# A change to a kernel

A Trainium2 kernel in raw Bass. Each change is traced through the code before it is run; then its result is given, and at the end why.

## The inputs

From the reference program:

~~~python
kernel_name = 'mk_audio_tower_d1_tok_audfeat768_r4_d629cf'
~~~

The reference program's inputs, by name, type and shape:

~~~text
x: float32 [64, 375, 192]
L0_tok_w: float32 [192, 192]
L0_attn_w_qkv: float32 [576, 192]
L0_attn_b_qkv: float32 [576]
L0_attn_w_proj: float32 [192, 192]
L0_attn_b_proj: float32 [192]
L0_attn_sw_qkv: float32 [576]
L0_attn_sw_proj: float32 [192]
L0_attn_s_a1: float32 [1]
L0_attn_s_attn: float32 [1]
L0_attn_s_a2: float32 [1]
L0_attn_s_a3: float32 [1]
L0_ffn_scale: float32 [192]
L0_ffn_gate_w: float32 [16, 192]
L0_ffn_gate_b: float32 [16]
L0_ffn_w1: float32 [16, 192, 384]
L0_ffn_b1: float32 [16, 384]
L0_ffn_w2: float32 [16, 192, 192]
L0_ffn_b2: float32 [16, 192]
~~~

## The kernel

This version passes the check below. Parts that the changes do not touch are left out, as marked.

~~~python
from contextlib import ExitStack
import concourse.bass as bass
import numpy as np
from concourse import mybir
BATCH, SEQ, C = 64, 375, 192
TOK = (SEQ - 2) // 2 + 1
REST = TOK - 128
BLOCKS = BATCH // 2
HEADS, DH = 12, 16
EXPERTS, TOPK = 16, 4
PAD = 64 - REST
REST_ROWS = ((0, REST), (64 + PAD, 128))
COLS = 384
SLOT_COL = (0, 256, 128)
# ... lines 15 to 20 stand in the diff
SHARE = UNITS // 2
GW = UNITS * UW
W1COLS = TILES * 256 + EXPERTS
WSCALE = 64.0
# ... lines 25 to 27 left out
LIMIT, ALPHA = 7.0, 1.702
GLU_MAX = LIMIT / (1.0 + float(np.exp(-ALPHA * LIMIT)))
EPS = 1e-5
LOOP_FROM, LOOP_TO = 4, 30
LAST_BODY = BLOCKS + 2
def build(nc, a):
# ... lines 34 to 36 left out
    with ctx:
        def sb(name, shape, d):
            return ctx.enter_context(nc.sbuf_tensor(name, shape, d))
        class Signal:
            def __init__(self, name, per=1):
                self.sem, self.per = ctx.enter_context(nc.semaphore(name)), per
            def at(self, b, i=0):
                v = b * self.per + (i + 1)
                return (prep.sem, 1) if isinstance(v, int) and v <= 0 else (self.sem, v)
        def plain(eng):
            eng.sem_inc(taken.sem, 1)
        id16 = sb("id16", [128, 128], f16)
        id32 = sb("id32", [128, 128], f32)
        sel = sb("sel", [32, TILES * 128], f16)
# ... lines 51 to 57 left out
        w2 = sb("w2", [128, TILES, C], f32)
# ... lines 59 to 63 left out
        qbias = sb("qbias", [128, 6], f32)
        vrow = sb("vrow", [128, 2, C], f32)
        prow = sb("prow", [128, 2, C], f32)
        lnscale = sb("lnscale", [128, 2], f32)
# ... lines 68 to 73 stand in the diff
        th = sb("th", [128, 3, C], f32)
        h1 = [sb(f"h1{i}", [128, 3, C], f32) for i in range(2)]
        hres = sb("hres", [128, 3, C], f32)
        xn = th
        split = sb("split", [128, 3, 2 * C], f16)
        hi, lo_rest, lo_main = split[:, :, 0:C], split[:, :, C:256], split[:, :, 256:384]
        xT = sb("xT", [128, 3, COLS], f16)
# ... lines 81 to 84 left out
        qf = sb("qf", [128, COLS], f32)
        qr = sb("qr", [128, COLS], f16)
        qT = [sb(f"qT{i}", [128, 3, COLS], f16) for i in range(2)]
        kT = [sb(f"kT{i}", [128, 3, COLS], f16) for i in range(2)]
        vt = [sb(f"vt{i}", [128, 4, HEADS, 32], bf16) for i in range(2)]
        y = sb("y", [128, UNITS, UW], f32)
        flat16 = [sb(n, [128, GW], f16) for n in ("ai", "q1", "xq")]
        ai, q1, xq = (v[:].rearrange("p (u n) -> p u n", u=UNITS) for v in flat16)
        ee = sb("ee", [128, UNITS, UW], f32)
        f4 = q1[:].bitcast(u16)
        pat = sb("pat", [128, GW + 12], i16)
        rmax = sb("rmax", [128, UNITS], f32)
        nmax = sb("nmax", [128, UNITS], f32)
        rsum = sb("rsum", [128, UNITS], f32)
        rs4 = sb("rs4", [128, UNITS], f32)
        pt = [sb(f"pt{i}", [128, 288], f32) for i in range(2)]
        of = sb("of", [128, COLS], f32)
        orr = sb("orr", [128, COLS], f16)
        oT = sb("oT", [128, GROUPS, COLS], f16)
# ... lines 104 to 110 stand in the diff
        cvar = sb("cvar", [128, 4], f32)
        crstd = sb("crstd", [128, 4], f32)
        cvar2 = sb("cvar2", [128, 4], f32)
        crstd2 = sb("crstd2", [128, 4], f32)
        res = [sb(f"res{i}", [128, 3, C], f32) for i in range(2)]
        tT = [sb(f"tT{i}", [128, 4, COLS], f16) for i in range(2)]
# ... lines 117 to 124 left out
        gr = sb("gr", [128, 3, EXPERTS], f32)
        gs = sb("gs", [128, 4], f32)
        gsr = sb("gsr", [128, 4], f32)
        gw = sb("gw", [128, 3, 48], f32)
# ... lines 129 to 138 stand in the diff
        bst = ee[:].rearrange("p u n -> p (u n)")[:, 0:768]
        bs = ee[:].rearrange("p u n -> p (u n)")[:, 1408:2176]
        bh = ee[:].rearrange("p u n -> p (u n)")[:, 1024:1408].bitcast(f16)
        bank = [ctx.enter_context(nc.psum_tensor(f"bank{i}", [128, 512], f32)) for i in range(8)]
        B_SC, B_PT, B_AV, B_Y1, B_G, B_L, B_W, B_Y0 = bank
# ... lines 144 to 146 left out
        stored = Signal("stored")
# ... lines 148 to 162 left out
        a_xT_ps = Signal("a_xT_ps", 2)
# ... lines 164 to 170 left out
        b_sc_ps = Signal("b_sc_ps", 24)
        b_y = Signal("b_y", 24)
        b_dve = Signal("b_dve", 3 * 18)
        b_sq = Signal("b_sq", 3)
        b_t4 = Signal("b_t4", 3)
        b_t4_act = Signal("b_t4_act", 3)
        b_sub = Signal("b_sub", 3)
        v_pt_ps = Signal("v_pt_ps", 12)
        v_pt = Signal("v_pt", 12)
        v_av_ps = Signal("v_av_ps", 12)
        v_lin = Signal("v_lin", 3)
        v_rnd = Signal("v_rnd", 3)
# ... lines 183 to 189 left out
        c_tanh = Signal("c_tanh")
        c_wT_ps = Signal("c_wT_ps")
        c_wT = Signal("c_wT", 2)
        d_g_ps = Signal("d_g_ps", TILES)
# ... lines 194 to 204 stand in the diff
        def runs_a(k):
            return not isinstance(k, int) or 0 <= k + 1 < BLOCKS
        def runs(b):
            return not isinstance(b, int) or 0 <= b < BLOCKS
        def slot_cols(t2d, s):
            return t2d[:, SLOT_COL[s]:SLOT_COL[s] + 128]
        A_HD, A_H, A_STAT, A_AGG, A_VAR, A_XN = range(6)
        (B_CLIP, B_MAX, B_MCLIP, B_NEG, B_SUB, B_CLAMP, B_Q1, B_XQ, B_P2, B_R, B_E, B_S, B_S4, B_RS4, B_F4, B_T6,
         B_MASK, B_PAT) = range(18)
        NB = 18
# ... lines 215 to 218 left out
        def b_steps(k, t):
            g, s = t // 8 - 1, t % 8
            b = k
            if g < 0:
                b, g = k - 1, GROUPS - 1
            return [(b, g, s)] if runs(b) else []
        def v_steps(k, t):
            if t < 0:
                return []
            b, g, i = {0: (k - 1, 1, t), 1: (k - 1, 2, t - 8), 2: (k, 0, t - 16)}[t // 8]
            return [(b, g, i)] if i < GH and runs(b) else []
# ... lines 230 to 241 left out
        def _(sp):
            for dst, src in [
                (id16[:], a["id16"]), (id32[:], a["id32"]), (sel[:], a["sel"]),
# ... lines 245 to 251 left out
                (ee[:].rearrange("p u n -> p (u n)")[:, 0:576].rearrange("p (t f) -> p t f", t=3), a["wp"]),
                (prow[:, 0, :], a["sp_row"].to_broadcast([128, C])),
                (prow[:, 1, :], a["bp_row"].to_broadcast([128, C])),
                (lnscale[:], a["lnscale"]), (vmask[:], a["vmask"]), (b2[32:48, :], a["b2"]), (w2[:, :, :], a["w2"]),
                            ]:
                sp.dma_start(dst, src).then_inc(ld_const.sem, 16)
            def load_x(b):
                sp.wait_ge(*a_dve.at(b - 1, A_H))
                for i in range(2):
                    row = a["x"][b * 2 + i, :]
                    sp.dma_start(x[:, i, :], row[0:128 * 2 * C].rearrange("(n f) -> n f", f=2 * C)
                                 ).then_inc(x_loaded.sem, 16)
                    sp.dma_start(x[REST_ROWS[i][0]:REST_ROWS[i][1], 2, :],
# ... lines 265 to 271 stand in the diff
                                 ).then_inc(stored.sem, 16)
            sp.wait_ge(prep.sem, 1)
            load_x(0)
            def body(k, par):
                if isinstance(k, int) and k == 0:
                    sp.wait_ge(prep.sem, PREP_DONE)
                    for c in range(9):
                        if c:
                            sp.wait_ge(w_ready.sem, c)
                        n = 768 if c < 8 else EXPERTS
                        sp.dma_start(wst[:, :, 0:n], a["w1"][:, :, 768 * c:768 * c + n]).then_inc(w_loaded.sem, 16)
                        for r in (64, 96):
                            sp.dma_start(bst[r:r + 1, 0:n], a["b1"][:, 768 * c:768 * c + n]).then_inc(w_loaded.sem, 16)
                if runs(k + 2):
                    load_x(k + 2)
                if runs(k - 3):
                    store(k - 3)
            bodies(sp, body)
            sp.wait_ge(stored.sem, 64 * BLOCKS)
        def misc_jobs(k, t):
            jobs = []
            if runs(k + 1):
                A = {0: ("difT0", a_difT, 0), 1: ("difT1", a_difT, 1), 3: ("sc0", a_tanh, 0), 4: ("sc1", a_tanh, 1),
                     9: ("xT0", a_xT, 0), 10: ("xT1", a_xT, 1), 11: ("qk0", a_qk_lin, 0), 13: ("qk1", a_qk_lin, 1),
                     17: ("qk2", a_qk_lin, 2), 21: ("qk3", a_qk_lin, 3)}
                if t in A:
                    jobs.append((A[t][0], k + 1, A[t][1], A[t][2]))
            if runs(k):
                A2 = {2: ("v0", a_v_dve, 0), 5: ("v1", a_v_dve, 5), 6: ("qk4", a_qk_lin, 4), 8: ("qk5", a_qk_lin, 5)}
                if t in A2:
                    jobs.append((A2[t][0], k, A2[t][1], A2[t][2]))
            if runs(k - 1):
                Cs = {14: ("pr0", c_dve, C_PROJ0), 15: ("pr1", c_dve, C_PROJ1), 18: ("tT0", c_tT, 0),
                      19: ("tT1", c_tT, 2), 20: ("gate", c_dve, C_GATE), 22: ("wT", c_wT, 1)}
                if t in Cs:
                    jobs.append((Cs[t][0], k - 1, Cs[t][1], Cs[t][2]))
            return jobs
        @block.tensor
        def _(pe):
            mm = nc.tensor.matmul
            last_reader = [None]
            def claim_w(k):
                if last_reader[0] is not None:
                    sig, off, i = last_reader[0]
                    pe.wait_ge(*sig.at(k + off, i))
            def misc(k, par, name, b, bpar):
                if name in ("difT0", "difT1"):
                    if name == "difT0":
                        pe.wait_ge(*a_dif.at(b))
                    for s in range(3):
                        c0, n = (0, 128) if name == "difT0" else (128, 64)
# ... lines 323 to 332 left out
                elif name in ("xT0", "xT1", "tT0", "tT1"):
# ... lines 334 to 342 left out
                    last.then_inc((a_xT_ps if A else c_tT_ps).sem, 1)
# ... lines 344 to 363 left out
                elif name == "gate":
# ... lines 365 to 367 left out
                    for s in range(3):
                        for n, (j, w) in enumerate([(0, w1h0), (1, w1h0), (2, w1hR), (0, w1l0), (3, w1l5)]):
                            last = mm(B_W[:, 16 * s:16 * s + 16], slot_cols(t_[:, j, :], s), w[:, g0:g0 + EXPERTS],
                                      start=n == 0, stop=n == 4)
                    last.then_inc(c_gate_ps.sem, 1)
                elif name == "wT":
                    pe.wait_ge(*c_dve.at(b, C_LO32))
                    plain(pe)
                    for s in range(3):
                        last = nc.tensor.transpose(slot_cols(B_W[0:48, 0:COLS], s), gw[:, s, :], id32[:])
                    last.then_inc(c_wT_ps.sem, 1)
            def body(k, par):
                d, dp = k - 2, par
                for t in range(STEPS):
                    on_d = runs(d)
                    if on_d:
                        if t == 0:
                            pe.wait_ge(*c_tT.at(d, 2))
                            pe.wait_ge(*c_wT.at(d, 1))
                            if isinstance(k, int) and k == 2:
                                pe.wait_ge(w_ready.sem, 9)
                        T = tT[dp]
                        c0 = 768 * (t // 3) + 128 * (t % 3)
                        def products(ps, col):
                            for n, (j, w) in enumerate([(0, w1h0), (1, w1h0), (2, w1hR), (0, w1l0), (3, w1l5)]):
                                last = mm(ps[:, 0:COLS], w[:, col:col + 128], T[:, j, :], start=n == 0, stop=n == 4)
# ... lines 394 to 403 stand in the diff
                                   start=s != 1, stop=False, skip_group_check=True)
# ... lines 405 to 413 stand in the diff
                        Q, K = qT[par][r0:r0 + DH, h // 4, :], kT[par][r0:r0 + DH, h // 4, :]
                        pe.wait_ge(*a_qk.at(k, 2 * (h // 4) + 1))
                        pe.wait_ge(*b_y.at(k, t - 1))
                        if t % 2 == 0:
                            for b in range(2):
                                last = mm(B_SC[:, UW * b:UW * b + UW], Q[:, 256 * b:256 * b + 128],
                                          K[:, KEY_COL[b]:KEY_COL[b] + UW], start=True, stop=True)
                        else:
                            for b in range(2):
                                last = mm(B_SC[64 * b:64 * b + 64, 0:UW], Q[:, 128 + 64 * b:192 + 64 * b],
                                          K[:, KEY_COL[b]:KEY_COL[b] + UW], start=True, stop=True)
                        last.then_inc(b_sc_ps.sem, 1)
                    for bv, g, i in v_steps(k, t - 1):
                        vp = (par + (0 if t > 15 else 1)) % 2
                        V = vt[vp]
                        P = pt[i % 2][:].bitcast(bf16)
                        if i == 0:
                            pe.wait_ge(*v_lin.at(bv, g - 1))
                            pe.wait_ge(*a_v_dve.at(bv, 9))
                        pe.wait_ge(*v_pt.at(bv, 4 * g + i))
                        for b in range(2):
                            o = B_AV[32 * i:32 * i + 32, 192 * b:192 * b + 192]
                            mm(o, V[:, b, 4 * g + i, :], P[:, 192 * b:192 * b + 192], start=True, stop=False)
                            last = mm(o, V[:, 2 + b, 4 * g + i, :], P[:, 384:576],
                                      start=False, stop=True)
                        last.then_inc(v_av_ps.sem, 1)
                    for bv, g, i in v_steps(k, t):
                        pp = pat
                        ps = B_PT[:].bitcast(f16)
                        src = pp[:].bitcast(f16)
                        pe.wait_ge(*b_dve.at(bv, NB * g + B_PAT))
                        pe.wait_ge(*v_pt.at(bv, 4 * g + i - 1))
                        main, rest = (0, REST), (128, -PAD)
                        for n in range(2):
                            w0, q0 = (3 * i + n) * UW, 384 + 64 * n
# ... lines 449 to 452 left out
                        w0 = (3 * i + 2) * UW
                        nc.tensor.transpose(ps[:, 128:256], src[:, w0 + main[1]:w0 + main[1] + 128], id16[:])
                        nc.tensor.transpose(ps[:, 128:192], src[0:64, w0 + main[0]:w0 + main[0] + 128],
                                            id16[0:64, 0:64])
                        for n in range(2):
                            rows, q0 = slice(64 * n, 64 * n + 64), 512 - 128 * n
# ... lines 459 to 480 stand in the diff
            pe.wait_ge(prep.sem, PREP_DONE)
            pe.wait_ge(prep_act.sem, 1)
            bodies(pe, body)
        @block.scalar
        def _(sc):
            S = nc.scalar
            def body(k, par):
                d, dp = k - 2, par
# ... lines 489 to 534 stand in the diff
                            sc.wait_ge(*a_sc_ps.at(b - 1, 1))
                            S.copy(dT[:, 0, :], B_W[:, 0:COLS]).then_inc(a_difT.sem, 1)
                        elif name == "difT1":
                            sc.wait_ge(*a_difT_ps.at(b, 1))
                            S.copy(dT[0:64, 1, :], B_W[0:64, 0:COLS]).then_inc(a_difT.sem, 1)
                        elif name in ("sc0", "sc1"):
                            i = int(name[2])
                            sc.wait_ge(*a_sc_ps.at(b, i))
                            sc.wait_ge(*a_dve.at(b - 1, A_HD))
                            n = 2 - i
                            S.activation(th[:, 2 * i:2 * i + n, :],
                                         B_W[:, 0:192 * n].rearrange("p (s c) -> p s c", s=n), ACT.Tanh, scale=0.5
                                         ).then_inc(a_tanh.sem, 1)
                        elif name in ("xT0", "xT1"):
                            i = int(name[2])
                            sc.wait_ge(*a_xT_ps.at(b, i))
                            if i == 0:
                                sc.wait_ge(*a_qk_ps.at(b - 1, 5))
                            n = 2 - i
                            S.copy(xT[:, 2 * i:2 * i + n, :].bitcast(f32), B_W[:, 0:192 * n].rearrange(
                                "p (s c) -> p s c", s=n)).then_inc(a_xT.sem, 1)
                        elif name[:2] == "qk":
                            i = int(name[2])
                            sc.wait_ge(*a_qk_ps.at(b, i))
                            sc.wait_ge(*a_qk_rnd.at(b, i - 1))
                            c = (i % 2) * 3 + i // 2
                            S.activation(qf[:], B_W[:, 0:COLS], ACT.Identity, scale=qscale[:, c:c + 1],
                                         bias=qbias[:, c:c + 1]).then_inc(a_qk_lin.sem, 1)
                        elif name == "tT0":
                            sc.wait_ge(*c_tT_ps.at(b, 0))
                            cp = (par + 1) % 2
                            S.copy(tT[cp][:, 0:2, :].bitcast(f32), B_W[:, 0:384].rearrange("p (s c) -> p s c", s=2)
                                   ).then_inc(c_tT.sem, 1)
                        elif name == "tT1":
                            sc.wait_ge(*c_tT_ps.at(b, 1))
                            cp = (par + 1) % 2
                            S.copy(tT[cp][:, 2, :].bitcast(f32), B_W[:, 0:192]).then_inc(c_tT.sem, 1)
                            S.copy(tT[cp][0:64, 3, :].bitcast(f32), B_W[0:64, 0:192]).then_inc(c_tT.sem, 1)
                        elif name == "wT":
                            sc.wait_ge(*c_wT_ps.at(b))
# ... lines 575 to 580 stand in the diff
                        S.copy(hres[:], h1[(par + 1) % 2][:]).then_inc(a_keep.sem, 1)
                    if t == 21 and runs(k - 1):
                        sc.wait_ge(*c_dve.at(k - 1, C_D))
                        S.activation(gt[:], gd[:], ACT.Tanh, scale=0.5).then_inc(c_tanh.sem, 1)
            sc.wait_ge(prep.sem, PREP_DONE)
            S.copy(consts[:, 31:32], magic[:]).then_inc(prep_act.sem, 1)
            def with_weights(k, par):
                if isinstance(k, int) and k == 0:
                    for c in range(9):
                        n = 768 if c < 8 else EXPERTS
                        sc.wait_ge(w_high.sem, c + 1)
                        S.copy(w1h0[:, 768 * c:768 * c + n], wtmp[0][:, 0:n])
                        S.copy(w1hR[:, 768 * c:768 * c + n], wtmp[1][:, 0:n]).then_inc(prep_act.sem, 1)
                body(k, par)
            bodies(sc, with_weights)
        @block.gpsimd
        def _(pool):
# ... lines 598 to 605 stand in the diff
                        tile(k - 3, TILES - 1, par)
                    if t >= 1 and runs(k - 2):
                        tile(k - 2, t - 1, par)
                    if t == 0 and runs(k + 1):
                        if not (isinstance(k, int)):
                            pool.wait_ge(x_loaded.sem, (k + 2) * 64)
                        else:
                            pool.wait_ge(x_loaded.sem, min((k + 2) * 64, 64 * BLOCKS))
                        xb = x
# ... lines 615 to 620 stand in the diff
                        G.tensor_tensor(rstd[:, 0:3], vare[:, 0:3], negh[:, 0:3], ALU.pow).then_inc(a_rstd.sem, 1)
                    if t == 16 and runs(k - 1):
                        pool.wait_ge(*c_dve.at(k - 1, C_VAR))
                        G.tensor_tensor(crstd[:, 0:3], cvar[:, 0:3], negh[:, 0:3], ALU.pow).then_inc(c_rstd.sem, 1)
                        pool.wait_ge(*c_dve.at(k - 1, C_V2))
                        G.tensor_tensor(crstd2[:, 0:3], cvar2[:, 0:3], negh[:, 0:3], ALU.pow).then_inc(c_rstd.sem, 1)
                    for b, g, s in b_steps(k, t):
                        if s == 5:
                            pool.wait_ge(*b_dve.at(b, NB * g + B_RS4))
                            plain(pool)
                            for i in range(UNITS - SHARE):
                                last = G.tensor_scalar(ee[:, i, :], ee[:, i, :], rs4[:, i:i + 1], 1.0, ALU.mult, ALU.mult)
# ... lines 633 to 636 left out
        def _(ve):
# ... lines 638 to 643 left out
            for tl in (x, *h1, dT, xT, qT[0], qT[1], kT[0], kT[1], vt[0], vt[1], pat, tT[0], tT[1],
                       res[0], res[1], hres, gs, vare, rstd, cvar, crstd, cvar2, crstd2):
                V.memset(tl[:], 0.0)
            step(V.memset(magic[:], MAGIC))
            for tl in (tT[0], tT[1]):
                V.memset(tl[64:65, 3, :], 1.0)
# ... lines 650 to 655 stand in the diff
            s1, sa, s2, s3 = (scal[:, i:i + 1] for i in range(4))
            i1, ia, i2, i3 = (iscal[:, i:i + 1] for i in range(4))
            tmp, tmq, tmr, xf0, bf_, cf = (cc(i) for i in range(10, 16))
            def ts(out, in0, sc1, sc2, op0, op1=ALU.bypass):
                if op1 == ALU.bypass:
                    return V.tensor_scalar(out, in0, sc1, None, op0)
                return V.tensor_scalar(out, in0, sc1, sc2, op0, op1)
            def floor(out, src):
                step(ts(tmq, src, MAGIC, MAGIC, ALU.add, ALU.subtract))
# ... lines 665 to 667 left out
            step(V.tensor_tensor(cc(KAPPA), tmp, ia, ALU.mult))
            step(ts(tmp, ia, -0.6931, None, ALU.mult))
            floor(xf0, tmp)
            step(ts(cc(KX), xf0, -1.0, None, ALU.mult))
            step(ts(cc(CLAMP), xf0, 30.0, None, ALU.mult))
            step(V.reciprocal(tmp, cc(KX)))
            step(ts(cc(NINVX), tmp, -1.0, None, ALU.mult))
            step(ts(cc(Q1OFF), tmp, 0.5, HMAGIC - 0.5, ALU.mult, ALU.add))
# ... lines 676 to 715 left out
            def stage_a_pool(b, par, hp):
                ve.wait_ge(*a_tanh.at(b, 1))
                V.scalar_tensor_tensor(th[:], th[:], 1.0, dif[:], ALU.add, ALU.mult).then_inc(a_dve.sem, 1)
# ... lines 719 to 724 left out
                ts(vare[:, 0:3], mv[:, :, 1], EPS, None, ALU.add).then_inc(a_dve.sem, 1)
# ... lines 726 to 736 left out
            def round_qk(b, par, i):
# ... lines 738 to 740 left out
                ts(qr[:], qf[:], MAGIC, MAGIC, ALU.add, ALU.subtract).then_inc(a_qk_rnd.sem, 1)
                ve.wait_ge(*a_qk_rnd.at(b, i))
                if i < 2:
                    ve.wait_ge(*b_sc_ps.at(b - 2, 23))
                ts(dst, qr[:], 127.0, -128.0, ALU.min, ALU.max).then_inc(a_qk.sem, 1)
            def values(b, par, i):
# ... lines 747 to 749 left out
                if i == 0:
                    ve.wait_ge(*v_av_ps.at(b - 2, 11))
# ... lines 752 to 756 left out
                V.tensor_tensor(vf[:, 0:n, :], vf[:, 0:n, :], row(1), ALU.add).then_inc(a_v_dve.sem, 1)
                ve.wait_ge(*a_v_dve.at(b, 5 * i + 1))
                ts(vf[:, 0:n, :], vf[:, 0:n, :], MAGIC, MAGIC, ALU.add, ALU.subtract).then_inc(a_v_dve.sem, 1)
# ... lines 760 to 763 left out
                if i == 0:
                    ts(vt[par][:, 0:2, :, 0:DH], heads, 2.0**64, None, ALU.mult).then_inc(a_v_dve.sem, 1)
# ... lines 766 to 769 left out
            def softmax_part(b, g, s, par):
                yb, pp = y, pat
                sem = b_dve.sem
                if s == 0:
                    ve.wait_ge(*b_y.at(b, 8 * g + 7))
                    ts(ai[:], yb[:], MAGIC, -128.0, ALU.subtract, ALU.max).then_inc(sem, 1)
                    ve.wait_ge(*b_dve.at(b, NB * g + B_CLIP))
                    V.tensor_reduce(rmax[:], ai[:], AX.X, ALU.max).then_inc(sem, 1)
                    ve.wait_ge(*b_dve.at(b, NB * g + B_MAX))
                    ts(rmax[:], rmax[:], 127.0, None, ALU.min).then_inc(sem, 1)
                    ve.wait_ge(*b_dve.at(b, NB * g + B_MCLIP))
                    ts(nmax[:], rmax[:], -1.0, None, ALU.mult).then_inc(sem, 1)
# ... lines 782 to 785 left out
                elif s == 2:
                    ve.wait_ge(*b_dve.at(b, NB * g + B_SUB))
                    ve.wait_ge(*b_sub.at(b, g))
                    ts(ai[:], ai[:], 0.0, cc(CLAMP), ALU.min, ALU.max).then_inc(sem, 1)
                    ve.wait_ge(*b_dve.at(b, NB * g + B_CLAMP))
                    ts(q1[:], ai[:], cc(NINVX), cc(Q1OFF), ALU.mult, ALU.add).then_inc(sem, 1)
                    ve.wait_ge(*b_dve.at(b, NB * g + B_Q1))
                    ts(xq[:], q1[:], HMAGIC, cc(KX), ALU.subtract, ALU.mult).then_inc(sem, 1)
                    ve.wait_ge(*b_dve.at(b, NB * g + B_XQ))
                    ts(q1[:].bitcast(i16), q1[:], -128.0, (HMAGIC + 127.0) * 128.0, ALU.mult, ALU.add).then_inc(sem, 1)
                    ve.wait_ge(*b_dve.at(b, NB * g + B_P2))
                    V.tensor_tensor(xq[:], ai[:], xq[:], ALU.add).then_inc(sem, 1)
                elif s == 3:
                    ve.wait_ge(*b_sq.at(b, g))
                    V.scalar_tensor_tensor(ee[:], ee[:], cc(CP), q1[:].bitcast(bf16), ALU.add, ALU.mult).then_inc(sem, 1)
                elif s == 4:
                    ve.wait_ge(*b_dve.at(b, NB * g + B_E))
                    V.tensor_reduce(rsum[:], ee[:], AX.X, ALU.add).then_inc(sem, 1)
                    ve.wait_ge(*b_dve.at(b, NB * g + B_S))
                    ts(rsum[:], rsum[:], 0.25, None, ALU.mult).then_inc(sem, 1)
                    ve.wait_ge(*b_dve.at(b, NB * g + B_S4))
                    V.reciprocal(rs4[:], rsum[:]).then_inc(sem, 1)
                elif s == 6:
                    ve.wait_ge(*b_t4.at(b, g))
                    ve.wait_ge(*b_t4_act.at(b, g))
                    hi = ee[:].rearrange("p u n -> p (u n)").bitcast(u16).rearrange("p (n w) -> p n w", w=2)[:, :, 1]
                    ts(f4.rearrange("p u n -> p (u n)"), hi, 0x3F80, 0, ALU.bitwise_and, ALU.bitwise_or).then_inc(sem, 1)
                    ve.wait_ge(*b_dve.at(b, NB * g + B_F4))
                    V.scalar_tensor_tensor(ee[:], f4.bitcast(bf16), 6.0, ee[:], ALU.subtract, ALU.mult).then_inc(sem, 1)
                    ve.wait_ge(*b_dve.at(b, NB * g + B_T6))
                elif s == 7:
                    ve.wait_ge(*v_pt_ps.at(b, 4 * (g - 1) + 3))
                    hi = ee[:].rearrange("p u n -> p (u n)").bitcast(u16).rearrange("p (n w) -> p n w", w=2)[:, :, 1]
                    ts(pp[:, 0:GW].bitcast(u16), hi, 0x7F80, 0, ALU.bitwise_and, ALU.bitwise_or).then_inc(sem, 1)
                    ve.wait_ge(*b_dve.at(b, NB * g + B_MASK))
                    ts(pp[:, 0:GW], pp[:, 0:GW], 115.0 * 128.0, 0.0, ALU.subtract, ALU.max).then_inc(sem, NB - 17)
            def attention_out(b, g):
                ve.wait_ge(*v_o.at(b, g - 1))
                ve.wait_ge(*v_lin.at(b, g))
                ts(orr[:], of[:], MAGIC, -128.0, ALU.subtract, ALU.max).then_inc(v_rnd.sem, 1)
                ve.wait_ge(*v_rnd.at(b, g))
# ... lines 827 to 829 left out
            def c_project(b, i):
                ve.wait_ge(*c_proj_ps.at(b, i))
                n = 2 - i
                V.tensor_tensor(pf[:, 2 * i:2 * i + n, :], B_W[:, 0:192 * n].rearrange("p (s c) -> p s c", s=n),
                                prow[:, 0, :].unsqueeze(1).to_broadcast([128, n, C]), ALU.mult).then_inc(c_dve.sem, 1)
            def c_residual(b):
# ... lines 836 to 838 left out
                V.tensor_tensor(pf[:], pf[:], prow[:, 1, :].unsqueeze(1).to_broadcast([128, 3, C]), ALU.add).then_inc(sem, 1)
                ve.wait_ge(*c_dve.at(b, C_BIAS))
                ts(pf[:], pf[:], MAGIC, MAGIC, ALU.add, ALU.subtract).then_inc(sem, 1)
# ... lines 842 to 844 left out
                V.scalar_tensor_tensor(h2[:], pf[:], s3, hres[:], ALU.mult, ALU.add).then_inc(sem, 1)
                ve.wait_ge(*c_dve.at(b, C_H2))
                norm(b, h2, cstats, cmv, c_dve, C_STAT, C_AGG)
                ts(cvar[:, 0:3], cmv[:, :, 1], EPS, None, ALU.add).then_inc(sem, 1)
            def c_rms(b):
                sem = c_dve.sem
                ve.wait_ge(*c_rstd.at(b, 0))
                V.tensor_tensor(cvar2[:, 0:3], cmv[:, :, 1], crstd[:, 0:3], ALU.mult).then_inc(sem, 1)
                ve.wait_ge(*c_dve.at(b, C_V1))
# ... lines 854 to 859 stand in the diff
                ve.wait_ge(*c_dve.at(b, C_XN))
                ve.wait_ge(*c_rstd.at(b, 1))
                for s in range(3):
# ... lines 863 to 869 stand in the diff
                V.tensor_tensor(lo_main, ct[:, :, 0:128], hi[:, :, 0:128], ALU.subtract).then_inc(sem, 1)
                V.tensor_tensor(res[rp][:], h2[:], cn[:], ALU.add).then_inc(sem, 1)
            def c_top(b):
                sem = c_dve.sem
                ve.wait_ge(*c_gate_ps.at(b))
                ts(g20[:, :, 0:EXPERTS], B_W[:, 0:48].rearrange("p (s e) -> p s e", s=3), 1.0 / WSCALE, None, ALU.mult
                   ).then_inc(sem, 1)
                ve.wait_ge(*c_dve.at(b, C_GATE))
                plain(ve)
# ... lines 879 to 884 left out
                plain(ve)
# ... lines 886 to 892 left out
            def c_weights(b):
                sem = c_dve.sem
                ve.wait_ge(*c_tanh.at(b))
                ts(gn[:], gt[:], 1.0, None, ALU.add).then_inc(sem, 1)
                ts(gr[:], gt[:], -1.0, 1.0, ALU.mult, ALU.add).then_inc(sem, 1)
# ... lines 898 to 904 left out
                V.tensor_reduce(gs[:, 0:3], gn[:], AX.X, ALU.add).then_inc(sem, 1)
# ... lines 906 to 909 left out
                                ).then_inc(sem, 1)
                ve.wait_ge(*c_dve.at(b, C_W))
                V.tensor_copy(gh16[:], gw[:, :, 32:48]).then_inc(sem, 1)
                ve.wait_ge(*c_dve.at(b, C_H16))
# ... lines 914 to 935 stand in the diff
                    cs = slice(768 * c, 768 * c + n)
                    ve.wait_ge(w_loaded.sem, 48 * (c + 1))
                    for i in range(2):
                        ts(wtmp[i][:, 0:n], wst[:, i, 0:n], lnscale[:, i:i + 1], WSCALE, ALU.mult, ALU.mult)
                    if c < 8:
                        ts(bs[64:128, 0:384], bst[64:128, 0:384], WSCALE, None, ALU.mult)
                        last = ts(bs[64:128, 384:768], bst[64:128, 384:768], 1.0, WSCALE, ALU.add, ALU.mult)
                    else:
                        last = ts(bs[64:128, 0:n], bst[64:128, 0:n], WSCALE, None, ALU.mult)
# ... lines 945 to 954 left out
            def body(k, par):
                if isinstance(k, int) and k == 0:
                    split_weights()
                d, dp = k - 2, par
                for t in range(STEPS):
                    if t == 0 and runs(d - 1):
# ... lines 961 to 968 stand in the diff
                    if t == 5 and runs(k + 1):
                        stage_a_pool(k + 1, (par + 1) % 2, (par + 1) % 2)
                    if t == 8 and runs(k + 1):
                        stage_a_split(k + 1, (par + 1) % 2)
                    if t in (12, 14, 18, 22) and runs(k + 1):
                        round_qk(k + 1, (par + 1) % 2, (12, 14, 18, 22).index(t))
                    if t in (7, 9) and runs(k):
                        round_qk(k, par, 4 + t // 9)
                    if t in (2, 5) and runs(k):
                        values(k, par, t // 5)
                    if t == 21 and runs(k):
                        attention_out(k, 0)
                    if t in (5, 13) and runs(k - 1):
                        attention_out(k - 1, 1 + t // 13)
                    if runs(k - 1):
# ... lines 984 to 989 left out
                        if t == 17:
                            c_split(k - 1, (par + 1) % 2)
# ... lines 992 to 999 left out
def constants():
    sel = np.zeros((32, TILES, 128), np.float16)
# ... lines 1002 to 1026 left out
def kernel(**inputs):
# ... lines 1028 to 1040 left out
    w2 = g("L0_ffn_w2").reshape(EXPERTS // 2, 2, C, C)
    w2 = np.concatenate([w2[:, 0, 0:128], w2[:, 1, 0:128], w2[:, 0, 128:C], w2[:, 1, 128:C]], axis=1)
    w2 = w2.reshape(TILES, 128, C).transpose(1, 0, 2)
# ... lines 1044 to 1072 left out
~~~

## The check

Each version is built for the chip and then run in the instruction-level simulator with its race detector on. The run must end, and the outputs must be finite and agree with the reference within bounds. A version can fail by a data race, a semaphore race, a deadlock, NaN or inf, wrong values, a read of memory that it has not written, or a refusal by the build. The simulator fills memory that was never written with NaN and refuses most reads of bytes that still belong to an earlier tile. The race detector takes semaphore waits and drains, with what follows from them, as order. Queue order serves between TensorE's matmuls and transposes, except in the row-tile case below; on another engine it does not order a compute instruction's write after an earlier compute instruction's read, whatever the distance. It also counts as data races, when nothing orders them, two engines on one PSUM bank and 32-partition quadrant, reads included; two matmuls from different row tiles of one tiling mode into one bank and quadrant; and two Pool instructions in which different Q7 cores both read or both write the same 16 partitions, the cores being counted from each operand's start partition. A wait on an engine's compute instruction covers its earlier compute instructions. Most reads of SBUF or PSUM bytes last written under another tensor's name are refused, padding included.

## Change 1, to the kernel above

~~~diff
--- before.py
+++ after.py
@@ -15,6 +15,7 @@
 KEY_COL = (0, 192 + PAD)
 TILES = EXPERTS * 3 // 2
 STEPS = 24
+RING, LRING = 6, 3
 GROUPS, GH = 3, 4
 UNITS = 3 * GH
 UW = TOK
@@ -68,6 +69,7 @@
         vmask = sb("vmask", [128, 2], f32)
         negh = sb("negh", [128, 4], f32)
         magic = sb("magic", [128, 1], f32)
+        lift = sb("lift", [128, 1], f32)
         x = sb("x", [128, 3, 2 * C], f32)
         dif = sb("dif", [128, 3, C], f32)
         dT = sb("dT", [128, 2, COLS], f32)
@@ -104,7 +106,7 @@
         pf = sb("pf", [128, 3, C], f32)
         vf = pf
         h2 = sb("h2", [128, 3, C], f32)
-        cn = sb("cn", [128, 3, C], f32)
+        cn = th
         ct = pf
         cstats = sb("cstats", [128, 3, 8], f32)
         cmv = sb("cmv", [128, 3, 2], f32)
@@ -129,10 +131,9 @@
         gh16 = sb("gh16", [128, 3, EXPERTS], f16)
         wT32 = [sb(f"wT32{i}", [48, COLS], f32) for i in range(2)]
         wT16 = [w[0:32, 0:COLS // 2].bitcast(f16) for w in wT32]
-        u = [sb(f"u{i}", [128, COLS], f32) for i in range(2)]
-        lc = [sb(f"lc{i}", [128, COLS], f32) for i in range(2)]
-        p = [sb(f"p{i}", [128, COLS], f32) for i in range(2)]
-        act = [sb(f"act{i}", [128, COLS], f32) for i in range(4)]
+        u = [sb(f"u{i}", [128, COLS], f32) for i in range(RING)]
+        lin = [sb(f"lin{i}", [128, COLS], f32) for i in range(LRING)]
+        wb = [sb(f"wb{i}", [128, COLS], f32) for i in range(LRING)]
         yo = sb("yo", [128, 3, C], f32)
         wst = y[:].rearrange("p u n -> p (u n)")[:, 0:1536].rearrange("p (t f) -> p t f", t=2)
         wtmp = [v[:].bitcast(f32) for v in flat16[1:]]
@@ -194,11 +195,13 @@
         d_l_ps = Signal("d_l_ps", TILES)
         d_w_ps = Signal("d_w_ps", TILES)
         d_u = Signal("d_u", TILES)
-        d_lc = Signal("d_lc", TILES)
+        d_v = Signal("d_v", TILES)
+        d_w = Signal("d_w", TILES)
         d_p = Signal("d_p", TILES)
         d_act = Signal("d_act", TILES)
         d_y_ps = Signal("d_y_ps", TILES)
-        d_out = Signal("d_out", 2)
+        d_sum = Signal("d_sum", 2)
+        d_out = Signal("d_out")
         KAPPA, KX, NINVX, Q1OFF, CLAMP, HB, CP, KO, KP3, S3C = range(10)
         def cc(i):
             return consts[:, i:i + 1]
@@ -265,7 +268,7 @@
                                  row[128 * 2 * C:TOK * 2 * C].rearrange("(n f) -> n f", f=2 * C)
                                  ).then_inc(x_loaded.sem, 16)
             def store(b):
-                sp.wait_ge(*d_out.at(b, 1))
+                sp.wait_ge(*d_out.at(b))
                 for i in range(2):
                     sp.dma_start(a["out"][b * 2 + i, 0:128, :], yo[:, i, :]).then_inc(stored.sem, 16)
                     sp.dma_start(a["out"][b * 2 + i, 128:TOK, :], yo[REST_ROWS[i][0]:REST_ROWS[i][1], 2, :]
@@ -394,10 +397,21 @@
                             return last
                         pe.wait_ge(*d_u.at(d, t - 1))
                         products(B_G, c0).then_inc(d_g_ps.sem, 1)
+                    for name, b, sig, i in misc_jobs(k, t):
+                        claim_w(k)
+                        if name == "difT1":
+                            plain(pe)
+                        off = 1 if name in ("difT0", "difT1", "sc0", "sc1", "xT0", "xT1", "qk0", "qk1", "qk2", "qk3") else (
+                            0 if name in ("v0", "v1", "qk4", "qk5") else -1)
+                        misc(k, par, name, b, (par + off) % 2)
+                        last_reader[0] = (sig, off, i)
+                    if on_d:
+                        pe.wait_ge(*d_v.at(d, t - 1))
+                        products(B_L, c0 + 384).then_inc(d_l_ps.sem, 1)
                     b3, t3 = (d, t - 3) if t >= 3 else (d - 1, t + 21)
                     if runs(b3):
                         if t3 == 0:
-                            pe.wait_ge(*d_out.at(b3 - 1, 1))
+                            pe.wait_ge(*d_sum.at(b3 - 1, 1))
                             for s in range(3):
                                 o = (B_Y0, B_Y1)[s // 2][:, 192 * (s % 2):192 * (s % 2) + 192]
                                 mm(o, slot_cols(wT32[b3 % 2 if isinstance(b3, int) else dp][32:48, :], s), b2[32:48, :],
@@ -405,9 +419,14 @@
                         pe.wait_ge(*d_act.at(b3, t3))
                         for s in range(3):
                             o = (B_Y0, B_Y1)[s // 2][:, 192 * (s % 2):192 * (s % 2) + 192]
-                            last = mm(o, slot_cols(act[t3 % 4][:, :], s), w2[:, t3, :], start=False,
+                            last = mm(o, slot_cols(u[t3 % RING][:, :], s), w2[:, t3, :], start=False,
                                       stop=t3 == TILES - 1, skip_group_check=True)
                         last.then_inc(d_y_ps.sem, 1)
+                    if on_d:
+                        claim_w(k)
+                        mm(B_W[:, 0:COLS], sel[:, 128 * t:128 * t + 128], wT16[dp], start=True, stop=True
+                           ).then_inc(d_w_ps.sem, 1)
+                        last_reader[0] = (d_w, -2, t)
                     if runs(k):
                         h = t // 2
                         r0 = 32 * (h % 4)
@@ -459,22 +478,6 @@
                             last = nc.tensor.transpose(ps[rows, q0:q0 + 64], src[rows, w0 + rest[n]:w0 + rest[n] + 64],
                                                        id16[rows, rows])
                         last.then_inc(v_pt_ps.sem, 1)
-                    for name, b, sig, i in misc_jobs(k, t):
-                        claim_w(k)
-                        if name == "difT1":
-                            plain(pe)
-                        off = 1 if name in ("difT0", "difT1", "sc0", "sc1", "xT0", "xT1", "qk0", "qk1", "qk2", "qk3") else (
-                            0 if name in ("v0", "v1", "qk4", "qk5") else -1)
-                        misc(k, par, name, b, (par + off) % 2)
-                        last_reader[0] = (sig, off, i)
-                    if on_d:
-                        pe.wait_ge(*d_lc.at(d, t - 1))
-                        products(B_L, c0 + 384).then_inc(d_l_ps.sem, 1)
-                    if on_d:
-                        claim_w(k)
-                        mm(B_W[:, 0:COLS], sel[:, 128 * t:128 * t + 128], wT16[dp], start=True, stop=True
-                           ).then_inc(d_w_ps.sem, 1)
-                        last_reader[0] = (d_p, -2, t)
                 if last_reader[0] is not None:
                     sig, off, i = last_reader[0]
                     last_reader[0] = (sig, off - 1, i)
@@ -489,46 +492,9 @@
                 for t in range(STEPS):
                     if runs(d):
                         sc.wait_ge(*d_g_ps.at(d, t))
-                        sc.wait_ge(*d_p.at(d, t - 2))
-                        S.activation(u[t % 2][:], B_G[:, 0:COLS], ACT.Gelu_apprx_sigmoid, scale=1.0 / WSCALE
+                        sc.wait_ge(*d_y_ps.at(d, t - RING))
+                        S.activation(u[t % RING][:], B_G[:, 0:COLS], ACT.Gelu_apprx_sigmoid, scale=1.0 / WSCALE
                                      ).then_inc(d_u.sem, 1)
-                    for b, g, s in b_steps(k, t):
-                        if s == 1:
-                            sc.wait_ge(*b_dve.at(b, NB * g + B_NEG))
-                            for i in range(UNITS - SHARE, UNITS):
-                                last = S.activation(ai[:, i, :], ai[:, i, :], ACT.Identity, bias=nmax[:, i:i + 1])
-                            last.then_inc(b_sub.sem, 1)
-                        if s == 5:
-                            sc.wait_ge(*b_dve.at(b, NB * g + B_RS4))
-                            for i in range(UNITS - SHARE, UNITS):
-                                last = S.activation(ee[:, i, :], ee[:, i, :], ACT.Copy, scale=rs4[:, i:i + 1])
-                            last.then_inc(b_t4_act.sem, 1)
-                        if s == 3:
-                            sc.wait_ge(*b_dve.at(b, NB * g + B_R))
-                            S.activation(ee[:], xq[:], ACT.Square, bias=cc(HB)).then_inc(b_sq.sem, 1)
-                    if runs(k):
-                        i = (t % 8) // 2 * 3
-                        g = t // 8
-                        yb = y
-                        sc.wait_ge(*b_sc_ps.at(k, t))
-                        if t % 8 == 0:
-                            sc.wait_ge(*b_dve.at(k, NB * (g - 1) + B_CLIP))
-                        if t % 2 == 0:
-                            S.activation(yb[:, i:i + 2, :], B_SC[:, 0:2 * UW].rearrange("p (u n) -> p u n", u=2),
-                                         ACT.Identity, scale=cc(KAPPA), bias=magic[:]).then_inc(b_y.sem, 1)
-                        else:
-                            S.activation(yb[:, i + 2, :], B_SC[:, 0:UW], ACT.Identity, scale=cc(KAPPA), bias=magic[:]
-                                         ).then_inc(b_y.sem, 1)
-                    for bv, g, i in v_steps(k, t):
-                        sc.wait_ge(*v_pt_ps.at(bv, 4 * g + i))
-                        sc.wait_ge(*v_av_ps.at(bv, 4 * g + i - 2))
-                        S.copy(pt[i % 2][:], B_PT[:, 0:288]).then_inc(v_pt.sem, 1)
-                    for bv, g, i in v_steps(k, t - 1):
-                        if i == 3:
-                            sc.wait_ge(*v_av_ps.at(bv, 4 * g + 3))
-                            sc.wait_ge(*v_rnd.at(bv, g - 1))
-                            S.activation(of[:], B_AV[:, 0:COLS], ACT.Identity, scale=cc(KO), bias=magic[:]
-                                         ).then_inc(v_lin.sem, 1)
                     for name, b, _, _ in misc_jobs(k, t):
                         if name == "difT0":
                             sc.wait_ge(*a_difT_ps.at(b, 0))
@@ -575,6 +541,55 @@
                             cp = (par + 1) % 2
                             S.copy(wT16[cp], B_W[0:32, 0:COLS]).then_inc(c_wT.sem, 1)
                             S.copy(wT32[cp][32:48, :], B_W[32:48, 0:COLS]).then_inc(c_wT.sem, 1)
+                    if runs(d):
+                        sc.wait_ge(*d_l_ps.at(d, t))
+                        sc.wait_ge(*d_act.at(d, t - LRING))
+                        S.activation(lin[t % LRING][:], B_L[:, 0:COLS], ACT.Relu, bias=lift[:]).then_inc(d_v.sem, 1)
+                        sc.wait_ge(*d_w_ps.at(d, t))
+                        S.copy(wb[t % LRING][:], B_W[:, 0:COLS]).then_inc(d_w.sem, 1)
+                    if t == 3 and runs(d - 1):
+                        sc.wait_ge(*d_y_ps.at(d - 1, TILES - 1))
+                        if not isinstance(d, int) or d - 1 > 0:
+                            sc.wait_ge(stored.sem, (d - 1) * 64)
+                        S.copy(yo[:, 0:2, :], B_Y0[:, 0:384].rearrange("p (s c) -> p s c", s=2)).then_inc(d_sum.sem, 1)
+                        S.copy(yo[:, 2, :], B_Y1[:, 0:192]).then_inc(d_sum.sem, 1)
+                    for b, g, s in b_steps(k, t):
+                        if s == 1:
+                            sc.wait_ge(*b_dve.at(b, NB * g + B_NEG))
+                            for i in range(UNITS - SHARE, UNITS):
+                                last = S.activation(ai[:, i, :], ai[:, i, :], ACT.Identity, bias=nmax[:, i:i + 1])
+                            last.then_inc(b_sub.sem, 1)
+                        if s == 5:
+                            sc.wait_ge(*b_dve.at(b, NB * g + B_RS4))
+                            for i in range(UNITS - SHARE, UNITS):
+                                last = S.activation(ee[:, i, :], ee[:, i, :], ACT.Copy, scale=rs4[:, i:i + 1])
+                            last.then_inc(b_t4_act.sem, 1)
+                        if s == 3:
+                            sc.wait_ge(*b_dve.at(b, NB * g + B_R))
+                            S.activation(ee[:], xq[:], ACT.Square, bias=cc(HB)).then_inc(b_sq.sem, 1)
+                    if runs(k):
+                        i = (t % 8) // 2 * 3
+                        g = t // 8
+                        yb = y
+                        sc.wait_ge(*b_sc_ps.at(k, t))
+                        if t % 8 == 0:
+                            sc.wait_ge(*b_dve.at(k, NB * (g - 1) + B_CLIP))
+                        if t % 2 == 0:
+                            S.activation(yb[:, i:i + 2, :], B_SC[:, 0:2 * UW].rearrange("p (u n) -> p u n", u=2),
+                                         ACT.Identity, scale=cc(KAPPA), bias=magic[:]).then_inc(b_y.sem, 1)
+                        else:
+                            S.activation(yb[:, i + 2, :], B_SC[:, 0:UW], ACT.Identity, scale=cc(KAPPA), bias=magic[:]
+                                         ).then_inc(b_y.sem, 1)
+                    for bv, g, i in v_steps(k, t):
+                        sc.wait_ge(*v_pt_ps.at(bv, 4 * g + i))
+                        sc.wait_ge(*v_av_ps.at(bv, 4 * g + i - 2))
+                        S.copy(pt[i % 2][:], B_PT[:, 0:288]).then_inc(v_pt.sem, 1)
+                    for bv, g, i in v_steps(k, t - 1):
+                        if i == 3:
+                            sc.wait_ge(*v_av_ps.at(bv, 4 * g + 3))
+                            sc.wait_ge(*v_rnd.at(bv, g - 1))
+                            S.activation(of[:], B_AV[:, 0:COLS], ACT.Identity, scale=cc(KO), bias=magic[:]
+                                         ).then_inc(v_lin.sem, 1)
                     if t == 3 and runs(k - 1):
                         sc.wait_ge(*a_dve.at(k - 1, A_H))
                         sc.wait_ge(*c_dve.at(k - 2, C_H2))
@@ -598,8 +613,7 @@
             G = nc.gpsimd
             def tile(b, t, par):
                 pool.wait_ge(*d_p.at(b, t))
-                pool.wait_ge(*d_y_ps.at(b, t - 4))
-                G.tensor_tensor(act[t % 4][:], p[t % 2][:], lc[t % 2][:], ALU.mult).then_inc(d_act.sem, 1)
+                G.tensor_tensor(u[t % RING][:], u[t % RING][:], lin[t % LRING][:], ALU.mult).then_inc(d_act.sem, 1)
             def body(k, par):
                 for t in range(STEPS):
                     if t == 0 and runs(k - 3):
@@ -615,6 +629,9 @@
                         pool.wait_ge(*a_dve.at(k, A_HD))
                         pool.wait_ge(*a_difT_ps.at(k, 1))
                         G.tensor_tensor(dif[:], xb[:, :, 0:C], xb[:, :, C:2 * C], ALU.subtract).then_inc(a_dif.sem, 1)
+                    if t == 4 and runs(k - 3):
+                        pool.wait_ge(*d_sum.at(k - 3, 1))
+                        G.tensor_tensor(yo[:], yo[:], res[(par + 1) % 2][:], ALU.add).then_inc(d_out.sem, 1)
                     if t == 7 and runs(k + 1):
                         pool.wait_ge(*a_dve.at(k + 1, A_VAR))
                         pool.wait_ge(*a_dve.at(k, A_XN))
@@ -650,6 +667,7 @@
                 V.memset(tl[96:97, 3, :], 1.0)
             V.memset(g20[:], BIG)
             V.memset(rep8[:], BIG)
+            V.memset(lift[:], (LIMIT - 1.0) * WSCALE)
             step(V.memset(negh[:], -0.5))
             ve.wait_ge(ld_const.sem, 16 * N_CONST)
             step(V.reciprocal(iscal[:], scal[:]))
@@ -854,6 +872,8 @@
                 V.tensor_tensor(cvar2[:, 0:3], cvar2[:, 0:3], crstd[:, 0:3], ALU.mult).then_inc(sem, 1)
             def c_split(b, rp):
                 sem = c_dve.sem
+                if not isinstance(b, int) or b + 2 < BLOCKS:
+                    ve.wait_ge(*a_xT_ps.at(b + 2, 1))
                 for s in range(3):
                     last = ts(cn[:, s, :], h2[:, s, :], cmv[:, s, 0:1], crstd[:, s:s + 1], ALU.subtract, ALU.mult)
                 last.then_inc(sem, 1)
@@ -863,7 +883,6 @@
                     last = ts(ct[:, s, :], cn[:, s, :], crstd2[:, s:s + 1], None, ALU.mult)
                 last.then_inc(sem, 1)
                 ve.wait_ge(*c_dve.at(b, C_T))
-                ve.wait_ge(*a_xT_ps.at(b + 2, 1)) if not isinstance(b, int) or b + 2 < BLOCKS else None
                 V.tensor_copy(hi, ct[:]).then_inc(sem, 1)
                 ve.wait_ge(*c_dve.at(b, C_HI))
                 V.tensor_tensor(lo_rest, ct[:, :, 128:C], hi[:, :, 128:C], ALU.subtract)
@@ -914,22 +933,11 @@
                 V.tensor_copy(gw[:, :, 0:16], gh16[:]).then_inc(sem, 1)
                 V.tensor_tensor(gw[:, :, 16:32], gw[:, :, 32:48], gh16[:], ALU.subtract).then_inc(sem, 1 + NC_ - 33)
             def tile(b, t):
-                ve.wait_ge(*d_l_ps.at(b, t))
-                ve.wait_ge(*d_act.at(b, t - 2))
-                ts(lc[t % 2][:], B_L[:, 0:COLS], (LIMIT + 1.0) * WSCALE, (1.0 - LIMIT) * WSCALE, ALU.min, ALU.max
-                   ).then_inc(d_lc.sem, 1)
-                ve.wait_ge(*d_w_ps.at(b, t))
-                ve.wait_ge(*d_u.at(b, t))
-                V.scalar_tensor_tensor(p[t % 2][:], u[t % 2][:], GLU_MAX, B_W[:, 0:COLS], ALU.min, ALU.mult
+                ve.wait_ge(*d_v.at(b, t))
+                ts(lin[t % LRING][:], lin[t % LRING][:], 2.0 * LIMIT * WSCALE, (1.0 - LIMIT) * WSCALE, ALU.min, ALU.add)
+                ve.wait_ge(*d_w.at(b, t))
+                V.scalar_tensor_tensor(u[t % RING][:], u[t % RING][:], GLU_MAX, wb[t % LRING][:], ALU.min, ALU.mult
                                        ).then_inc(d_p.sem, 1)
-            def finish(b, rp):
-                ve.wait_ge(*d_y_ps.at(b, TILES - 1))
-                v = (b) * 64
-                if not isinstance(b, int) or b > 0:
-                    ve.wait_ge(stored.sem, v)
-                V.tensor_tensor(yo[:, 0:2, :], B_Y0[:, 0:384].rearrange("p (s c) -> p s c", s=2), res[rp][:, 0:2, :],
-                                ALU.add).then_inc(d_out.sem, 1)
-                V.tensor_tensor(yo[:, 2, :], B_Y1[:, 0:192], res[rp][:, 2, :], ALU.add).then_inc(d_out.sem, 1)
             def split_weights():
                 for c in range(9):
                     n = 768 if c < 8 else EXPERTS
@@ -961,8 +969,6 @@
                         tile(d - 1, TILES - 1)
                     if t >= 1 and runs(d):
                         tile(d, t - 1)
-                    if t == 3 and runs(d - 1):
-                        finish(d - 1, (dp + 1) % 2)
                     for b, g, s in b_steps(k, t):
                         if s != 3:
                             softmax_part(b, g, s, par if t >= 8 else (par + 1) % 2)
~~~

### Trace

1. The diff in order.
- Constants: RING = 6, LRING = 3.
- Memory: `lift` [128, 1] is added; `cn` becomes `th`; `lc`, `p`, `act` go; `u` grows to six, and `lin` and `wb` have three each.
- Signals: `d_lc` goes; `d_v`, `d_w`, `d_sum` (per 2) arrive; `d_out` becomes per 1.
- SP `store` waits `d_out.at(b)`.
- TensorE: the misc block and `products(B_L)` move ahead of the y matmuls; the sel matmul into B_W moves to just after them; the y group's start now waits on `d_sum`.
- ScalarE: `u` is gated on `d_y_ps`; misc comes right after it; then `lin`, `wb` and the `yo` copies; then the softmax, score, pt and of work.
- Pool: `tile` multiplies `u` by `lin` in place; at t == 4 it adds `res` into `yo`.
- VectorE: `lift` memset, an earlier `a_xT_ps` wait in `c_split`, a new `tile`, `finish` removed.

2. Arithmetic of the linear branch. The old code clamped B_L to [(1-7)·64, (7+1)·64] = [-384, 512]. The new code takes relu(L + 384), then min 896, then adds -384. That spans [-384, 512], the same range. `lift` is memset before PREP_DONE and ScalarE starts with `sc.wait_ge(prep.sem, PREP_DONE)`, so it is written in time. The values agree.

3. Ring `lin`. ScalarE writes slot t % 3 after `d_act.at(d, t - LRING)`. At t = 5 it waits for tile 2, whose Pool multiply read slot 2 and itself followed `d_p`. VectorE's clamp has no increment, but `d_p` comes from a later VectorE instruction and covers it. At t = 0 with d = 1 the value is 24 - 3 + 1 = 22, tile 21 of the previous block, slot 0. 24 divides by 3, so slots line up.

4. Ring `wb`. VectorE reads slot t % 3 before it raises `d_p`, and Pool's `d_act` follows that. The `lin` wait of the same step, issued just before the `wb` copy, therefore covers the reuse.

5. Ring `u`. The writer waits `d_y_ps.at(d, t - RING)`; the y matmul of t-6 ran in step t-3. VectorE rewrites after `d_v(t)`, which ScalarE raises after its `u` write. Pool rewrites after `d_p`, TensorE reads after `d_act`. At d = 0, t < 6 the value is at most 0 and the wait falls to prep. 24 divides by 6. This ring is ordered.

6. PSUM banks. B_G is rewritten after `d_u(t-1)`, B_L after `d_v(t-1)`. B_W is claimed through `last_reader`, now `(d_w, -2, t)`, whose copy on ScalarE is the real last reader. No bank is left unordered.

7. Does the earlier misc placement block? Misc at step t on TensorE claims `d_w(t-1)`, raised in ScalarE's step t-1. ScalarE evacuates misc before `lin`, matching TensorE, which issues misc before B_L. Where VectorE is the reader (t = 2, 5, 14, 15, 20), its visible earlier work in the step needs ScalarE results of step t-1. The s == 3 softmax needs `b_sq` of the same step (t = 3, 11, 19), and none of those steps has a VectorE misc reader. Nothing sticks here; the bodies of `v`, `pr` and part of `c_top` are left out.

8. The y group's start. TensorE in step t, when d runs, issues: G(t), misc, L(t), then y for t-3, then the sel matmul W(t). At t = 3 it has t3 = 0 and executes `pe.wait_ge(*d_sum.at(b3 - 1, 1))` with b3 = d. Only after that does it issue `mm(B_W[:, 0:COLS], sel...).then_inc(d_w_ps.sem, 1)` for t = 3. Who raises `d_sum`? Only the two ScalarE copies into `yo`, under `if t == 3 and runs(d - 1)`.

9. ScalarE in step 3 issues: `u(3)`, sc0, then `sc.wait_ge(*d_l_ps.at(d, t))` and `lin`, then `sc.wait_ge(*d_w_ps.at(d, t))` and the `wb` copy, and only then the `yo` copies. Real numbers are needed.
- k = 2, d = 0, t = 3: `d_sum.at(-1, 1)` is -2 + 2 = 0, replaced by prep. It passes; `runs(d - 1)` is false, so ScalarE has no copy. No trouble.
- k = 3, d = 1, t = 3: TensorE waits `d_sum.at(0, 1)` = 0 + 2 = 2. The semaphore is 0, since no copy has run. `d_w_ps` stands at 24 + 3 = 27 (t = 0, 1, 2 of d = 1).
- ScalarE waits `d_w_ps.at(1, 3)` = 24 + 4 = 28. It can reach 28 only by TensorE's sel matmul of t = 3, which stands behind the `d_sum` wait.

10. Could either wait be met otherwise? All other bumps of `d_w_ps` are later sel matmuls on the same TensorE queue. `d_sum` has no VectorE source, since `finish` is gone. In the old order the sum was released by VectorE's `finish`, which of block d's tiles had only to follow tile(d, 2), so TensorE's wait was served by another engine. Now TensorE waits on ScalarE and ScalarE on TensorE, in every schedule. The cycle is closed at k = 3, which lies in the unrolled part before LOOP_FROM = 4.

11. Remaining places. `yo`: Pool adds after `d_sum.at(k - 3, 1)`, and SP stores after `d_out`; ScalarE waits `stored` at (d-1)·64 before rewriting, which covers block d-2. `res[(par + 1) % 2]` matches the slot that `c_split` wrote for block k-3, and the next write of it follows Pool's step-16 `c_rstd`.

12. `cn = th`: `c_split` at t = 17 waits `a_xT_ps.at(b + 2, 1)`, the transposes at t = 10 that read `xn`; the next tanh write is at t = 3 of the next body, behind ScalarE's t = 21 wait on C_D. That alias holds.

13. Space and legality. The rings add 12 tiles and drop 10, +3072 bytes; `cn` gives back 2304, and `lift` is tiny, so growth is under 1 KiB and the total cannot be formed from the printed lines. Pool touches only SBUF (`u`, `lin`, `yo`, `res`), as the Trainium skill's PSUM page requires of GpSimd. ScalarE reads PSUM legally.

14. Weighing. Rings, banks and aliases come out ordered and the values are right. The one fault is certain and independent of timing: at k = 3, t = 3 TensorE holds for `d_sum` ≥ 2 while ScalarE holds for `d_w_ps` ≥ 28. No race was found ahead of it. The forecast is that the run hangs there.

Verdict before the run: it deadlocks (chance of passing: 3 in 100).

### Result

The version deadlocked.

~~~text
DeadlockException: Deadlock detected!
simulate(): machine quiescent with 48 timeline(s) still parked — deadlock:
  core 0 I-11218: parked on SemWait { wait: SyncWait { sync_type: semaphore, id: 155, ant_name: Some("d_p"), wait_mode: sem_ge_imm, wait_value: Some(28), wait_reg: None }, receive_overhead_ns: 35 }
  core 0 I-13107: parked on SemWait { wait: SyncWait { sync_type: semaphore, id: 130, ant_name: Some("b_sq"), wait_mode: sem_ge_imm, wait_value: Some(9), wait_reg: None }, receive_overhead_ns: 7 }
[cut]
~~~

## Trying a fix

Step 9's cycle at k = 3, t = 3 fits. `b_sq` 9 = 2·3 + 3 is VectorE's wait behind ScalarE's blocked `wb` copy; Pool's `d_p` 28 = 24 + 4 needs VectorE's next step. The rest is cut. The `yo` copies must precede the `d_w_ps` wait.

~~~diff
--- before.py
+++ after.py
@@ -542,4 +542,10 @@
                             S.copy(wT16[cp], B_W[0:32, 0:COLS]).then_inc(c_wT.sem, 1)
                             S.copy(wT32[cp][32:48, :], B_W[32:48, 0:COLS]).then_inc(c_wT.sem, 1)
+                    if t == 3 and runs(d - 1):
+                        sc.wait_ge(*d_y_ps.at(d - 1, TILES - 1))
+                        if not isinstance(d, int) or d - 1 > 0:
+                            sc.wait_ge(stored.sem, (d - 1) * 64)
+                        S.copy(yo[:, 0:2, :], B_Y0[:, 0:384].rearrange("p (s c) -> p s c", s=2)).then_inc(d_sum.sem, 1)
+                        S.copy(yo[:, 2, :], B_Y1[:, 0:192]).then_inc(d_sum.sem, 1)
                     if runs(d):
                         sc.wait_ge(*d_l_ps.at(d, t))
@@ -548,10 +554,4 @@
                         sc.wait_ge(*d_w_ps.at(d, t))
                         S.copy(wb[t % LRING][:], B_W[:, 0:COLS]).then_inc(d_w.sem, 1)
-                    if t == 3 and runs(d - 1):
-                        sc.wait_ge(*d_y_ps.at(d - 1, TILES - 1))
-                        if not isinstance(d, int) or d - 1 > 0:
-                            sc.wait_ge(stored.sem, (d - 1) * 64)
-                        S.copy(yo[:, 0:2, :], B_Y0[:, 0:384].rearrange("p (s c) -> p s c", s=2)).then_inc(d_sum.sem, 1)
-                        S.copy(yo[:, 2, :], B_Y1[:, 0:192]).then_inc(d_sum.sem, 1)
                     for b, g, s in b_steps(k, t):
                         if s == 1:
~~~

TensorE raises `d_y_ps` for the previous block's tile 23 in step 2, before its `d_sum` wait, and `stored` concerns a block that Pool finished one body earlier. Both copies can therefore run, release the y group and then the sel matmul. Counts, the order of increments on each semaphore and space stay the same. The remaining risk is a race or a second cycle that the early hang hid, above all in the rolled loop or in lines left out. Chance of passing: 85 in 100.

The patched version passed the check.

The run confirms that the cycle is gone and that no race or second hang lay behind it in the simulator; the patched version was not run on a chip. The patch cures the fault and keeps the whole change. At t = 3 it puts `lin` behind the `stored` wait and the two `yo` copies. `lin` already followed tile 23's y matmuls, because TensorE issues L(3), which raises the `d_l_ps` count that `lin` waits for, after them. "The `yo` copies must precede the `d_w_ps` wait" is too strong: issuing the sel matmul before TensorE's `d_sum` wait would also break the cycle.

## Why change 1 failed

The rule comes from the code: an instruction stands behind every unmet wait ahead of it on its engine's in-order stream. Before the change VectorE's `finish` released the accumulators, and it needed nothing that TensorE issued after its own wait in step 3. The Trainium skill's page on debugging hangs lists unsatisfiable semaphore waits as a cause, so a chip would hang too; not run.

The trace in hindsight. The forecast was right, and for the right cause; steps 8 to 10 decided it. The values recount correctly, including the space figures of step 13 and the value 22 of step 3. One detail of step 12 most likely does not hold: it says that the transposes at t = 10 read `xn`. Their body is left out, but the old code placed the `a_xT_ps` wait just before `hi` is overwritten, and `xT` takes their result as f16 bits, so they most likely read the f16 `split`, not the f32 `th`. The verdict on the alias is unaffected. Step 7 touched left-out bodies of `v`, `pr` and `c_top` and said so; the patched version keeps the same misc placement, so the simulator found no block there. Its pass also means that no race was reported on the `u`, `lin` and `wb` rings or on the `th` alias.

To carry over. When the evacuation of an accumulator moves to another engine, list that engine's waits ahead of it in its stream, those of earlier steps included, and check that none needs, directly or through another engine, an instruction which the producer issues after its own wait for the evacuation.
